# A change to a kernel

A Trainium2 kernel in Tile for eight cores. Each change is traced through the code before it is run; then its result is given, and at the end why.

## The inputs

From the reference program:

~~~python
kernel_name = 'mk_xattn_ffn_d1_seqx_r4_8832a4'
~~~

The reference program's inputs, by name, type and shape, before any split over the cores:

~~~text
x: bfloat16 [16, 128, 256]
ctx_1024: bfloat16 [16, 128, 256]
L0_xattn_w_q: bfloat16 [256, 256]
L0_xattn_b_q: bfloat16 [256]
L0_xattn_w_k: bfloat16 [256, 256]
L0_xattn_b_k: bfloat16 [256]
L0_xattn_w_v: bfloat16 [256, 256]
L0_xattn_b_v: bfloat16 [256]
L0_xattn_w_o: bfloat16 [256, 256]
L0_xattn_b_o: bfloat16 [256]
L0_ffn_W_fc: bfloat16 [1024, 256]
L0_ffn_W_proj: bfloat16 [256, 1024]
~~~

## The kernel

This version passes the check below.

~~~python
from contextlib import ExitStack
import concourse.tile as tile
from concourse import bass, mybir
from concourse.libnrt import (
    PhysicalAddress,
    get_dma_mask_from_physical,
    logical_to_physical_core_id,
)
CORES = 8
EPS = 1e-5
ALL = ("core_a", "core_b", "hbm")
def input_shard_spec():
    return {
        "x": (ALL, None, None), "ctx_1024": (ALL, None, None),
        "L0_ffn_W_fc": (ALL, None), "L0_ffn_W_proj": (None, ALL),
    }
def lif_thresholds(beta=0.9, steps=5):
    def count(y):
        mem, n = 0.0, 0
        for _ in range(steps):
            mem = beta * mem + y - (1.0 if mem > 1.0 else 0.0)
            n += mem > 1.0
        return n
    out = []
    for k in range(1, steps + 1):
        lo, hi = 0.0, 4.0
        for _ in range(80):
            mid = 0.5 * (lo + hi)
            lo, hi = (lo, mid) if count(mid) >= k else (mid, hi)
        out.append(lo)
    return out
def kernel(tc: tile.TileContext, ins: dict, outs: list) -> None:
    nc = tc.nc
    bf, f16, f32, i32 = mybir.dt.bfloat16, mybir.dt.float16, mybir.dt.float32, mybir.dt.int32
    Alu, Act = mybir.AluOpType, mybir.ActivationFunctionType
    P, D, H, F, NB = 128, 256, 16, 1024, 2
    S5 = 5.0
    out = outs[0]
    with (
        tc.sbuf_pool(name="const", bufs=1) as cp,
        tc.sbuf_pool(name="work", bufs=2) as wp,
        tc.psum_pool(name="psum", bufs=1) as ps,
    ):
        ring, taken = list(range(8)), [0]
        def bank(shape, dt=f32, at=None):
            if at is None:
                at = ring.pop(0)
                ring.append(at)
            taken[0] += 1
            return ps.tile(shape, dt, name=f"s{taken[0]}", offset=2048 * at)
        def vcopy(dst, src):
            nc.vector.tensor_copy(dst, src)
        def acopy(dst, src):
            nc.scalar.copy(dst, src)
        def mm(dst, lhsT, rhs, start=True, stop=True, **kw):
            nc.tensor.matmul(dst, lhsT=lhsT, rhs=rhs, start=start, stop=stop, **kw)
        with tc.manual_schedule(), ExitStack() as ctx_stack:
            def load(name, ap, shape):
                t = cp.tile(shape, bf, name=name)
                nc.sync.dma_start(out=t[:], in_=ap)
                return t
            def wload(n):
                return load(n, ins["L0_xattn_" + n][:, :].rearrange("(c p) d -> p c d", p=P), [P, 2, D])
            x = load("x_sb", ins["x"][:, :, :].rearrange("b s d -> s b d"), [P, NB, D])
            ctx = load("ctx_sb", ins["ctx_1024"][:, :, :].rearrange("b s d -> s b d"), [P, NB, D])
            wk, wq = wload("w_k"), wload("w_q")
            wfc = load("wfc", ins["L0_ffn_W_fc"][:, :], [P, 1, D])
            wpr = load("wpr", ins["L0_ffn_W_proj"][:, :].rearrange("(c p) f -> p c f", p=P), [P, 2, P])
            wv, wo = wload("w_v"), wload("w_o")
            bqk = cp.tile([P, D], bf, name="bqk")
            bv = cp.tile([P, D], bf, name="bv")
            bo = cp.tile([P, D], bf, name="bo")
            def bload(eng, t, i, n):
                eng.dma_start(out=t[i:i + 1, :], in_=ins["L0_xattn_" + n][:].unsqueeze(0))
            junk = cp.tile([P, D], bf, name="junk")
            nc.vector.memset(junk[:], 0.5)
            for t in (bqk, bv):
                nc.vector.memset(t[:].bitcast(mybir.dt.uint32), 0)
            ident = cp.tile([P, P], bf, name="ident")
            nc.gpsimd.memset(ident[:], 1.0)
            nc.gpsimd.affine_select(
                out=ident[:], in_=ident[:], pattern=[[1, P]], compare_op=Alu.is_equal,
                fill=0.0, base=0, channel_multiplier=-1,
            )
            pidx = cp.tile([P, 1], i32, name="pidx")
            nc.gpsimd.iota(pidx[:], pattern=[[0, 1]], base=0, channel_multiplier=1)
            bload(nc.gpsimd, bqk, 0, "b_k")
            bload(nc.gpsimd, bqk, 1, "b_q")
            bload(nc.gpsimd, bv, 0, "b_v")
            nc.gpsimd.dma_start(out=bo[:], in_=ins["L0_xattn_b_o"][:].unsqueeze(0).to_broadcast([P, D]))
            def warm(n, cols=D, at=None):
                wt = bank([P, D], at=at)
                for _ in range(n):
                    mm(wt[:, :cols], junk[:, :P], junk[:, :cols])
            warm(11)
            mhalf = cp.tile([P, 1], f32, name="mhalf")
            nc.vector.memset(mhalf[:], -0.5)
            V = cp.tile([P, NB, H + 2, 17], bf, name="V")
            nc.vector.memset(V[:, :, :, 16:17], 1.0)
            nc.vector.memset(V[:, :, H:, :], 1.0)
            pbit = cp.tile([P, 1], i32, name="pbit")
            nc.vector.tensor_scalar(pbit[:], pidx[:], 16, None, Alu.bitwise_and)
            mask = cp.tile([P, 2], f32, name="mask")
            nc.vector.tensor_scalar(mask[:, 1:2], pbit[:], 0.25 / 16, None, Alu.mult)
            nc.vector.tensor_scalar(mask[:, 0:1], mask[:, 1:2], -1.0, 0.25, Alu.mult, Alu.add)
            parity = cp.tile([P, 2], f32, name="parity")
            nc.vector.tensor_scalar(parity[:], mask[:], 4.0, None, Alu.mult)
            cen = cp.tile([P, 2, D], bf, name="cen")
            nc.vector.memset(cen[:], -1.0 / D)
            for c in range(2):
                nc.vector.tensor_scalar(cen[:, c, c * P:(c + 1) * P], ident[:], -1.0 / D, None, Alu.add)
            ident5 = cp.tile([P, P], bf, name="ident5")
            nc.vector.tensor_scalar(ident5[:], ident[:], S5, None, Alu.mult)
            wmine = cp.tile([P, 4, P], bf, name="wmine")
            wall = cp.tile([P, CORES, 4 * P], bf, name="wall")
            every = [cp.tile([P, CORES - 1, D], bf, name=f"every{b}") for b in range(NB)]
            cc = ctx_stack.enter_context(tc.collective(
                replica_groups=[list(range(CORES))], shared_outs=[t[:] for t in (wall, *every)], sems=1 + NB))
            stats = cp.tile([P, NB, 6], f32, name="stats")
            mv = cp.tile([P, NB, 2], f32, name="mv")
            rstd = cp.tile([P, NB], f32, name="rstd")
            xn = cp.tile([P, NB, D], bf, name="xn")
            xc = cp.tile([P, NB, D], bf, name="xc")
            for b in range(NB):
                nc.vector.bn_stats(stats[:, b, :], x[:, b, :])
                nc.vector.bn_aggr(mv[:, b, :], stats[:, b, :])
                nc.vector.tensor_scalar(rstd[:, b:b + 1], mv[:, b, 1:2], EPS, None, Alu.add)
                nc.gpsimd.tensor_tensor(rstd[:, b:b + 1], rstd[:, b:b + 1], mhalf[:], Alu.pow)
            def norm_apply(b):
                nc.vector.tensor_scalar(
                    xn[:, b, :], x[:, b, :], mv[:, b, 0:1], rstd[:, b:b + 1], Alu.subtract, Alu.mult
                )
            def transposed(dst, src, rs, cs, copy, at=None):
                pt = bank([P, len(cs), len(rs), P], bf, at)
                for i, c in enumerate(cs):
                    for j, r in enumerate(rs):
                        nc.tensor.transpose(pt[:, i, j, :], src[:, r, c * P:(c + 1) * P], ident[:])
                to = dst[:, cs[0]:cs[-1] + 1, rs[0] * P:(rs[-1] + 1) * P]
                if copy is None:
                    return lambda eng: eng(to, pt[:].rearrange("p c r q -> p c (r q)"))
                copy(to, pt[:].rearrange("p c r q -> p c (r q)"))
            def sq(name):
                return cp.tile([P, 2, D], bf, name=name)
            ctxT, xnT, wkT, wqT, wvT, woC = (
                sq(n) for n in ("ctxT", "xnT", "wkT", "wqT", "wvT", "woC"))
            K = cp.tile([P, 2, D], bf, name="K")
            Q = cp.tile([P, 2, 2, D], bf, name="Q")
            kept = {}
            def keep(name, b, shape, dt=bf):
                if (name, b) not in kept:
                    kept[name, b] = cp.tile(shape, dt, name=f"{name}{b}")
                return kept[name, b]
            def bsl(b):
                return slice(b * P, (b + 1) * P)
            def proj(pt, wT, actT, bias, b, c):
                mm(pt, bqk[:, c * P:(c + 1) * P], pick(bias), True, False)
                for k in range(2):
                    mm(pt, wT[:, k, c * P:(c + 1) * P], actT[:, k, bsl(b)], False, k == 1)
            def kproj(b, copy):
                kt = bank([P, 2, P])
                for c in range(2):
                    proj(kt[:, c, :], wkT, ctxT, 0, b, c)
                copy(K[:, :, bsl(b)], kt[:])
            def qproj(b, c, eng):
                qt = bank([P, P])
                proj(qt[:], wqT, xnT, 1, b, c)
                if eng == "v":
                    nc.vector.tensor_tensor(
                        Q[:, c, :, bsl(b)], qt[:].unsqueeze(1).to_broadcast([P, 2, P]),
                        mask[:].unsqueeze(2).to_broadcast([P, 2, P]), Alu.mult)
                else:
                    for i in range(2):
                        nc.scalar.mul(Q[:, c, i, bsl(b)], qt[:], mask[:, i:i + 1])
            def qproj_both(b):
                qt = bank([P, 2, P])
                for c in range(2):
                    proj(qt[:, c, :], wqT, xnT, 1, b, c)
                nc.vector.tensor_tensor(
                    Q[:, :, :, bsl(b)], qt[:].unsqueeze(2).to_broadcast([P, 2, 2, P]),
                    mask[:].unsqueeze(1).unsqueeze(3).to_broadcast([P, 2, 2, P]), Alu.mult)
            E = {}
            def scores(b, j):
                sc = bank([P, 2, 2, P])
                for c in range(2):
                    mm(sc[:, c, :, :], K[32 * j:32 * j + 32, c, bsl(b)], Q[32 * j:32 * j + 32, c, :, bsl(b)],
                       tile_position=(32 * j, 0))
                e = cp.tile([P, 2, 2, P], bf, name=f"e{b}{j}")
                nc.scalar.activation(e[:], sc[:], Act.Exp)
                E[b, j] = e
            def values():
                vt = bank([P, NB, D])
                for b in range(NB):
                    mm(vt[:, b, :], pick(0), bv[:], True, False)
                    for k in range(2):
                        mm(vt[:, b, :], ctxT[:, k, bsl(b)], wvT[:, k, :], False, k == 1)
                def scaled(b):
                    to, frm = V[:, b, 0:H, 0:16], vt[:, b, :].rearrange("p (h e) -> p h e", e=16)
                    if b:
                        nc.scalar.mul(to, frm, S5)
                    else:
                        nc.vector.tensor_scalar(to, frm, S5, None, Alu.mult)
                return scaled
            def pick(i):
                return ident[:, i:i + 1].to_broadcast([P, P])
            thetas = lif_thresholds()
            heads = cp.tile([P, 2, 8], bf, name="heads")
            for i, scale in enumerate((1.0 / 64, 1.0)):
                nc.gpsimd.memset(heads[:, i, :], scale)
            for base, step, sign in ((0, 16, -1), (15, 16, 1)):
                nc.gpsimd.affine_select(
                    out=heads[:], in_=heads[:], pattern=[[0, 2], [sign * step, 8]], compare_op=Alu.is_ge,
                    fill=0.0, base=base, channel_multiplier=-sign,
                )
            ones = cp.tile([P, 1], bf, name="ones")
            nc.gpsimd.memset(ones[:], 1.0)
            mean_w = cp.tile([P, 1], bf, name="mean_w")
            nc.gpsimd.memset(mean_w[:], 1.0 / D)
            transposed(ctxT, ctx, (0, 1), (0, 1), acopy)
            transposed(wkT, wk, (0, 1), (0, 1), acopy)
            norm_apply(0)
            transposed(wqT, wq, (0, 1), (0, 1), vcopy)
            transposed(xnT, xn, (0,), (0, 1), vcopy)
            norm_apply(1)
            kproj(0, acopy)
            bsum = cp.tile([P, 1], f32, name="bsum")
            mean = cp.tile([P, NB], f32, name="mean")
            xb = cp.tile([P, NB, D], f32, name="xb")
            nc.vector.reduce_sum(bsum[:], bo[:], axis=mybir.AxisListType.X)
            def add_bias(b):
                nc.gpsimd.tensor_tensor(xb[:, b, :], x[:, b, :], bo[:], Alu.add)
            def center(b):
                nc.gpsimd.tensor_tensor(
                    xc[:, b, :], xb[:, b, :], mean[:, b:b + 1].to_broadcast([P, D]), Alu.subtract)
            sqk = cp.tile([P, 2, D], bf, name="sqk")
            nc.gpsimd.tensor_tensor(sqk[:, :, bsl(0)], K[:, :, bsl(0)], K[:, :, bsl(0)], Alu.mult)
            nc.gpsimd.tensor_scalar(bsum[:], bsum[:], 1.0 / D, None, Alu.mult)
            nc.gpsimd.tensor_tensor(mean[:], mv[:, :, 0], bsum[:].to_broadcast([P, NB]), Alu.add)
            qproj(0, 0, "v")
            qproj(0, 1, "a")
            transposed(xnT, xn, (1,), (0, 1), vcopy)
            kproj(1, acopy)
            wmt = bank([P, 4, P], bf)
            for k in range(2):
                nc.tensor.transpose(wmt[:, k, :], wfc[:, 0, k * P:(k + 1) * P], ident[:])
                nc.tensor.transpose(wmt[:, 2 + k, :], wpr[:, k, :], ident[:])
            vcopy(wmine[:], wmt[:])
            transposed(wvT, wv, (0, 1), (0, 1), vcopy)
            inc = cc.remote_dma_broadcast_einops(
                wall[:], wmine[:].rearrange("p k f -> p (k f)"), remote_sem=cc.sems[0], repeat="R p f -> S p R f")
            cc.wait_inc(cc.sems[0], inc, acquire=[wall[:]])
            nc.gpsimd.tensor_tensor(sqk[:, :, bsl(1)], K[:, :, bsl(1)], K[:, :, bsl(1)], Alu.mult)
            for b in range(NB):
                add_bias(b)
                center(b)
            NORM_LIMIT = 8.0
            sqq0 = cp.tile([P, 2, 2, P], bf, name="sqq0")
            sqq1 = cp.tile([P, 2, P], bf, name="sqq1")
            nc.vector.tensor_tensor(sqq0[:], Q[:, :, :, bsl(0)], Q[:, :, :, bsl(0)], Alu.mult)
            for j in range(4):
                scores(0, j)
            qt = bank([P, 2, P])
            for c in range(2):
                proj(qt[:, c, :], wqT, xnT, 1, 1, c)
            q1 = cp.tile([P, 2, P], bf, name="q1")
            nc.vector.tensor_scalar(q1[:], qt[:], 0.25, None, Alu.mult)
            nc.vector.tensor_tensor(sqq1[:], q1[:], q1[:], Alu.mult)
            scale_values = values()
            scale_values(0)
            wct = bank([P, 2, D])
            def center_wo(k):
                for r in range(2):
                    mm(wct[:, k, :], wo[:, r, k * P:(k + 1) * P], cen[:, r, :], r == 0, r == 1)
            norms_ps = bank([P, 67])
            norms = norms_ps[:, :64].rearrange("p (a c b h) -> p a c b h", a=2, c=2, b=NB)
            def norms_k(b):
                for c in range(2):
                    mm(norms[:, 0, c, b, :], sqk[:, c, bsl(b)], heads[:, 0, :])
            norms_k(0)
            for c in range(2):
                for i in range(2):
                    mm(norms[:, 1, c, 0, :], sqq0[:, c, i, :], heads[:, 1, :], i == 0, i == 1)
            for k in range(2):
                for r in range(2):
                    mm(norms_ps[:, 64 + k:65 + k], wo[:, r, k * P:(k + 1) * P], mean_w[:], r == 0, r == 1)
            norms_k(1)
            for c in range(2):
                mm(norms[:, 1, c, 1, :], sqq1[:, c, :], heads[:, 1, :])
            center_wo(0)
            scale_values(1)
            within = cp.tile([P, 64], bf, name="within")
            counts = cp.tile([P, 1], bf, name="counts")
            count = cp.tile([1, 1], i32, name="count")
            wom = cp.tile([P, 2], bf, name="wom")
            nc.vector.tensor_scalar(
                within[:], norms_ps[:, :64], NORM_LIMIT, 0.0, Alu.is_le, Alu.add,
                accum_out=counts[:])
            for i in range(2):
                nc.vector.tensor_scalar(Q[:, :, i, bsl(1)], q1[:], parity[:, i:i + 1], None, Alu.mult)
            def safe_scores(b):
                for j in range(4):
                    sc = bank([P, 2, 2, P])
                    for c in range(2):
                        for i in range(2):
                            mm(sc[:, c, i, :], Q[32 * j:32 * j + 32, c, i, bsl(b)], K[32 * j:32 * j + 32, c, bsl(b)],
                               tile_position=(32 * j, 0))
                    top = wp.tile([P, 2, 2], f32, name="top")
                    nc.vector.reduce_max(top[:], sc[:], axis=mybir.AxisListType.X)
                    less = wp.tile([P, 2, 2, P], f32, name="less")
                    nc.vector.tensor_tensor(
                        less[:], sc[:], top[:].unsqueeze(3).to_broadcast([P, 2, 2, P]), Alu.subtract)
                    eb = wp.tile([P, 2, 2, P], bf, name="eb")
                    nc.scalar.activation(eb[:], less[:], Act.Exp)
                    et = bank([P, 2, 2, P], bf)
                    for c in range(2):
                        for i in range(2):
                            nc.tensor.transpose(et[:, c, i, :], eb[:, c, i, :], ident[:])
                    vcopy(E[b, j][:], et[:])
            fin = cp.tile([P, NB, D], bf, name="fin")
            atts, attTs, xcps, x2cs, x2s = {}, {}, {}, {}, {}
            rs, h2s, yss, inds, means = {}, {}, {}, {}, {}
            def weigh(b, half, at=None):
                at = bank([P, 2, 4, 3, 17], at=at)
                for jj in range(2):
                    j = 2 * half + jj
                    for c in range(2):
                        for i in range(2):
                            h = 8 * c + 2 * j + i
                            mm(at[:, c, 2 * jj + i], E[b, j][:, c, i, :], V[:, b, h:h + 3, :])
                return at[:, :, :, 0, :]
            def divide(b, half, at, between=lambda: None):
                att = atts[b] = keep("att", b, [P, 2, 2, 4, 16])
                rec = wp.tile([P, 2, 4], f32, name="rec")
                nc.vector.reciprocal(rec[:], at[:, :, :, 16])
                between()
                nc.vector.tensor_tensor(
                    att[:, :, half], at[:, :, :, 0:16], rec[:].unsqueeze(3).to_broadcast([P, 2, 4, 16]), Alu.mult)
            def attend(b, half, at=None):
                divide(b, half, weigh(b, half, at))
            def attend_T(b, copy):
                atp = bank([P, 2, P], bf)
                attf = atts[b][:].rearrange("p c n h e -> p (c n h e)")
                for k in range(2):
                    nc.tensor.transpose(atp[:, k, :], attf[:, k * P:(k + 1) * P], ident[:])
                attT = keep("attT", b, [P, 2, P])
                copy(attT[:], atp[:])
                attTs[b] = attT
            def center2_start(b):
                xcps[b] = [bank([P, P]) for _ in range(2)]
                for c in range(2):
                    cs = slice(c * P, (c + 1) * P)
                    mm(xcps[b][c][:], xc[:, b, cs], ident5[:], True, False)
            def center2(b, copies):
                x2c = wp.tile([P, 2, P], bf, name="x2c")
                for c in range(2):
                    for k in range(2):
                        mm(xcps[b][c][:], woC[:, k, c * P:(c + 1) * P], attTs[b][:, k, :], False, k == 1)
                    copies[c](x2c[:, c, :], xcps[b][c][:])
                x2cs[b] = x2c
            def variance(b):
                sqr = wp.tile([P, 2, P], bf, name="sqr")
                nc.gpsimd.tensor_tensor(sqr[:], x2cs[b][:], x2cs[b][:], Alu.mult)
                vb = bank([P, 2])
                for k in range(2):
                    mm(vb[:, 1:2], attTs[b][:, k, :], wom[:, k:k + 1], k == 0, k == 1)
                for c in range(2):
                    mm(vb[:, 0:1], sqr[:, c, :], mean_w[:], c == 0, c == 1)
                inv = wp.tile([P, 1], f32, name="inv")
                nc.vector.tensor_scalar(inv[:], vb[:, 0:1], EPS * S5 * S5, None, Alu.add)
                nc.vector.reciprocal(inv[:], inv[:])
                means[b] = wp.tile([P, 1], f32, name="mean2")
                nc.vector.tensor_scalar(means[b][:], vb[:, 1:2], 0.2, mean[:, b:b + 1], Alu.mult, Alu.add)
                return inv
            def residual(b, parts):
                for n in range(parts):
                    x2s[b, n] = bank([P, D // parts], at=X2[b] if n == 0 else ring.pop(0))
                    for c in range(n * 2 // parts, (n + 1) * 2 // parts):
                        lo = c * P - n * D // parts
                        mm(x2s[b, n][:, lo:lo + P], x2cs[b][:, c, :], ident[:], lo == 0, False)
            hidden_units = ((0, 3), (3, 6), (6, 8))
            def hidden(b, n, eng):
                lo, hi = hidden_units[n]
                if n == 0:
                    rs[b] = wp.tile([P, 8, P], bf, name="r")
                    h2s[b] = wp.tile([P, 8, P], bf, name="h2")
                hp = bank([P, hi - lo, P])
                for f in range(lo, hi):
                    for k in range(2):
                        mm(hp[:, f - lo, :], wall[:, f, k * P:(k + 1) * P], x2cs[b][:, k, :], k == 0, k == 1)
                if eng == "v":
                    nc.vector.tensor_scalar(rs[b][:, lo:hi, :], hp[:], 0.0, None, Alu.max)
                else:
                    nc.scalar.activation(rs[b][:, lo:hi, :], hp[:], Act.Relu)
            def square(b, n):
                lo, hi = hidden_units[n]
                nc.vector.tensor_tensor(h2s[b][:, lo:hi, :], rs[b][:, lo:hi, :], rs[b][:, lo:hi, :], Alu.mult)
            def drive(b, n, parts):
                lo, hi = n * D // parts, (n + 1) * D // parts
                y = bank([P, hi - lo])
                for f in range(8):
                    mm(y[:], h2s[b][:, f, :], wall[:, f, 2 * P + lo:2 * P + hi], f == 0, f == 7)
                yss[b, n] = y, lo, hi
            def drive_out(b, n, inv, eng):
                ps_y, lo, hi = yss[b, n]
                yss[b, n] = y = wp.tile([P, hi - lo], f16, name=f"y{b}{n}")
                if eng == "v":
                    nc.vector.tensor_scalar(y[:], ps_y[:], inv[:], None, Alu.mult)
                else:
                    nc.scalar.activation(y[:], ps_y[:], Act.Copy, scale=inv[:])
                inds[b, n] = wp.tile([P, 5, hi - lo], bf, name=f"ind{b}{n}"), lo, hi
            def spikes(b, n):
                for k, th in enumerate(lif_thresholds()):
                    nc.vector.tensor_scalar(inds[b, n][0][:, k, :], yss[b, n][:], th, None, Alu.is_gt)
            def add_spikes(b, n):
                ind, lo, hi = inds[b, n]
                for k in range(5):
                    mm(x2s[b, n][:], ident[:], ind[:, k, :], False, k == 4)
            def finish(b, n):
                _, lo, hi = inds[b, n]
                nc.vector.scalar_tensor_tensor(
                    fin[:, b, lo:hi], x2s[b, n][:], 0.2, means[b][:].to_broadcast([P, hi - lo]), Alu.mult, Alu.add)
            first = weigh(0, 0)
            mm(norms_ps[:1, 66:], counts[:], ones[:])
            center_wo(1)
            acopy(woC[:], wct[:])
            second = weigh(0, 1)
            vcopy(count[:], norms_ps[:1, 66:])
            divide(0, 0, first)
            divide(0, 1, second)
            for j in range(4):
                scores(1, j)
            vcopy(wom[:], norms_ps[:, 64:66])
            X2 = ring[1], ring[0]
            del ring[:2]
            engines = [mybir.EngineType.PE, mybir.EngineType.Activation, mybir.EngineType.DVE]
            n_within = nc.values_load(count[:], engines=engines)
            with tc.If(n_within != 64 * P, preferred_fallthrough_block=False):
                for b in range(NB):
                    safe_scores(b)
                attend(0, 0)
                attend(0, 1)
            attend_T(0, vcopy)
            center2_start(0)
            warm(3, at=X2[1])
            center2(0, (vcopy, acopy))
            attend(1, 0, X2[0])
            attend(1, 1)
            hidden(0, 0, "a")
            hidden(0, 1, "a")
            attend_T(1, vcopy)
            hidden(0, 2, "a")
            center2_start(1)
            square(0, 0)
            square(0, 1)
            center2(1, (acopy, acopy))
            square(0, 2)
            residual(0, 1)
            t0 = variance(0)
            drive(0, 0, 1)
            drive_out(0, 0, t0, "a")
            spikes(0, 0)
            hidden(1, 0, "a")
            hidden(1, 1, "a")
            hidden(1, 2, "a")
            for n in range(3):
                square(1, n)
            residual(1, 2)
            t1 = variance(1)
            add_spikes(0, 0)
            finish(0, 0)
            drive(1, 0, 2)
            drive_out(1, 0, t1, "a")
            spikes(1, 0)
            drive(1, 1, 2)
            drive_out(1, 1, t1, "a")
            spikes(1, 1)
            add_spikes(1, 0)
            add_spikes(1, 1)
            finish(1, 0)
            finish(1, 1)
            dst = out[:, :, :].rearrange("(r b) s d -> s b r d", b=NB)
            for arm in tc.SwitchCoreId([mybir.EngineType.Pool, mybir.EngineType.SP], n=128):
                rank = arm.logical % CORES
                node = arm.logical - rank
                to = PhysicalAddress.from_phys(logical_to_physical_core_id(node))
                if rank == 0:
                    cc.wait_entry_barrier(synchronizes=[e[:] for e in every])
                    total = 0
                    for r in range(1, CORES):
                        frm = logical_to_physical_core_id(node + r)
                        total += bin(get_dma_mask_from_physical(frm, to.phys)).count("1")
                for b in range(NB):
                    if rank:
                        cc.remote_dma(
                            every[b][:, rank - 1, :], fin[:, b, :], remote_sem=cc.sems[1 + b],
                            pid=to.pnc, routing_id=to.rid,
                            dma_engine_mask=get_dma_mask_from_physical(arm.pa.phys, to.phys),
                        )
                    else:
                        nc.sync.dma_start(out=dst[:, b, 0, :], in_=fin[:, b, :])
                        cc.wait_inc(cc.sems[1 + b], total, acquire=[every[b][:]])
                        nc.sync.dma_start(out=dst[:, b, 1:, :], in_=every[b][:])
~~~

## The check

Each version is built for the chip and then run in the instruction-level simulator with its race detector on. The run must end, and the outputs must be finite and agree with the reference within bounds. A version can fail by a data race, a semaphore race, a deadlock, NaN or inf, wrong values, a read of memory that it has not written, or a refusal by the build. The simulator fills memory that was never written with NaN and refuses most reads of bytes that still belong to an earlier tile. Tile gives a tile its slot at its first write; tiles of one tag take their slots in the order in which the code first writes them, while other ready work may be reordered; a deadlock over slots is found when the kernel is built.

## Change 1, to the kernel above

~~~diff
--- before.py
+++ after.py
@@ -195,10 +195,7 @@
                         mm(vt[:, b, :], ctxT[:, k, bsl(b)], wvT[:, k, :], False, k == 1)
                 def scaled(b):
                     to, frm = V[:, b, 0:H, 0:16], vt[:, b, :].rearrange("p (h e) -> p h e", e=16)
-                    if b:
-                        nc.scalar.mul(to, frm, S5)
-                    else:
-                        nc.vector.tensor_scalar(to, frm, S5, None, Alu.mult)
+                    nc.vector.tensor_scalar(to, frm, S5, None, Alu.mult)
                 return scaled
             def pick(i):
                 return ident[:, i:i + 1].to_broadcast([P, P])
@@ -286,7 +283,6 @@
             for c in range(2):
                 mm(norms[:, 1, c, 1, :], sqq1[:, c, :], heads[:, 1, :])
             center_wo(0)
-            scale_values(1)
             within = cp.tile([P, 64], bf, name="within")
             counts = cp.tile([P, 1], bf, name="counts")
             count = cp.tile([1, 1], i32, name="count")
@@ -426,11 +422,12 @@
             vcopy(count[:], norms_ps[:1, 66:])
             divide(0, 0, first)
             divide(0, 1, second)
+            ring[:] = ring[:3] + [ring[6], ring[4], ring[5], ring[7], ring[3]]
             for j in range(4):
                 scores(1, j)
             vcopy(wom[:], norms_ps[:, 64:66])
             X2 = ring[1], ring[0]
-            del ring[:2]
+            ring[:] = ring[2:3] + ring[4:] + ring[3:4]
             engines = [mybir.EngineType.PE, mybir.EngineType.Activation, mybir.EngineType.DVE]
             n_within = nc.values_load(count[:], engines=engines)
             with tc.If(n_within != 64 * P, preferred_fallthrough_block=False):
@@ -439,9 +436,10 @@
                 attend(0, 0)
                 attend(0, 1)
             attend_T(0, vcopy)
+            scale_values(1)
             center2_start(0)
             warm(3, at=X2[1])
-            center2(0, (vcopy, acopy))
+            center2(0, (vcopy, vcopy))
             attend(1, 0, X2[0])
             attend(1, 1)
             hidden(0, 0, "a")
~~~

### Trace

1. Hunks in order.
 - `scaled(b)`: both batches now use `nc.vector.tensor_scalar`, from `vt` (PSUM) to `V` (SBUF).
 - `scale_values(1)` is removed after `center_wo(0)`.
 - `ring[:] = ring[:3] + [...]` is inserted before `scores(1, j)`, and `del ring[:2]` becomes a second permutation. Both move PSUM banks.
 - `scale_values(1)` reappears after `attend_T(0, vcopy)`, which is after the `tc.If`.
 - `center2(0, ...)` copies both halves on VectorE.
 No semaphore, shape or tag changes.

2. Legality of the new operands. `tensor_scalar` reads one PSUM tensor, fp32, and writes bf16 to SBUF; the batch 0 call has the same form. `vcopy(x2c[:, 1, :], xcps[0][1][:])` also goes PSUM to SBUF. The Trainium skill's PSUM page allows VectorE at most one PSUM tensor input, and each has one. Both are legal.

3. Banks up to the first permutation. `bank()` pops the front and appends it.
 - Calls 0 to 11 (`warm` to the `wvT` transpose) take 0..7, 0, 1, 2, 3.
 - `scores(0, 0..3)` take 4, 5, 6, 7; `qt` takes 0; `vt` in `values()` takes 1; `wct` takes 2; `norms_ps` takes 3.
 - `first` takes 4 and `second` takes 5.
 The ring is then [6,7,0,1,2,3,4,5].

4. The permutations. The first gives [6,7,0] + [4,2,3,5,1]. `scores(1, 0..3)` take 6, 7, 0, 4, leaving [2,3,5,1,6,7,0,4]. `X2 = ring[1], ring[0]` is (3, 2). The second gives [5] + [6,7,0,4] + [1] = [5,6,7,0,4,1]. Six banks remain, with 2 and 3 reserved: no bank is lost or doubled.

5. Does `scores(1, 3)` destroy `first` in bank 4? `divide(0, 0, first)` holds the last reads of it and stands before `scores(1, j)`. Its release needs only earlier instructions, so no loss there. Bank 1 was evidently skipped so that `vt` stays live.

6. Straight path after the If. `attend_T(0)` takes 5. `scale_values(1)` reads bank 1. `center2_start(0)` takes 6, 7; `attend(1, 0, X2[0])` takes 3; `attend(1, 1)` takes 0; `hidden(0, 0)` takes 4; `hidden(0, 1)` takes 1. That reuse of bank 1 follows the last read of `vt`. `V[:, 1]` is written before `weigh(1, ...)` reads it. At the end, `residual(1, 2)` takes 2 and pops 0, `variance(1)` takes 4, and the two `drive` calls take 1 and 5; each earlier tile has had its last reader by then.

7. Does anything inside the `tc.If` use bank 1 while `vt` is live? `safe_scores` calls `bank` twice per j. For b = 0: j = 0 gives `sc` 5 and `et` 6; j = 1 gives `sc` 7 and `et` 0; j = 2 gives `sc` 4 and `et` 1. So `nc.tensor.transpose(et[:, c, i, :], ...)` for b = 0, j = 2 is a first write into bank 1. The If makes 16 + 2 = 18 calls, three trips around six banks, so bank 1 is taken again later, lastly by `attend(0, 1)`; the ring leaves the If unchanged.

8. Who still needs `vt` there? `scale_values(1)` reads `vt[:, 1, :]`, and it is traced after the whole If. Before the change both reads of `vt` stood ahead of the If, so bank 1 was free in it. Now the `et` tile needs the bank that `vt` owns, and the release of `vt` depends on all its accessors, including one after the If. The If is scheduled as a discrete unit, and `tc.manual_schedule()` is the surrounding order, so the later VectorE read cannot be moved ahead of the branch.

9. Does it matter that the branch may never be taken? `n_within != 64 * P` is a runtime value, but the If body is traced and given slots at build whatever the data. The wait of `et` on `vt` and the position of `scale_values(1)` behind the If form a cycle: bank 1 waits for the read, and the read waits for the If.

10. Remaining places. `attend(0, ...)` inside the If reads only `V[:, 0]`, scaled earlier. `center2(0)` loses only a ScalarE copy; `x2c` is still fully written before `hidden` reads it. No remote semaphore is touched.

11. Ranking. The certain fault is the live `vt` in bank 1 across an If whose body allocates bank 1; it is met at build as a slot deadlock. Were fixed-offset tiles not held until release, an untaken branch could let the version run correctly, since the straight path is clean. A build-time deadlock is the forecast.

Verdict before the run: it deadlocks (chance of passing: 17 in 100).

### Result

The version deadlocked.

~~~text
concourse.bass_interp.DeadlockException: Deadlock detected!
Tile s32_455 (needed by I-409, BassTileConditionalBlock from kernel.py::433) is waiting for a slot of tag 'offset=2048 bytes=2048 bufs=1 align_bytes=32' of pool 'psum' (bufs=1); all of that tag's slots are held by s18_319.
If the tiles on a line above must be live at the same time, raise bufs= for their tag or give some of them another tag.
If tiles on the same bytes must be live at the same time, give one of them other bytes, for example with offset= or a larger ring window.
Core 0, ins I-571, InstMatmult from kernel.py::339 deadlocked waiting for instruction I-569, InstTensorTensor from kernel.py::331 to complete in instruction I-571
Core 0, ins I-571, InstMatmult from kernel.py::339 deadlocked waiting for instruction I-557, InstTensorTensor from kernel.py::331 to complete in instruction I-571
Core 0, ins I-571, InstMatmult from kernel.py::339 deadlocked waiting for instruction I-409, BassTileConditionalBlock from kernel.py::433 to start in instruction I-571
Core 0, ins I-571, InstMatmult from kernel.py::339 deadlocked waiting for instruction I-513, InstMatmult from kernel.py::56 to start in instruction I-571
Core 0, ins I-572, InstMatmult from kernel.py::339 deadlocked waiting for instruction I-571, InstMatmult from kernel.py::339 to start in instruction I-572
Core 0, ins I-572, InstMatmult from kernel.py::339 deadlocked waiting for instruction I-513, InstMatmult from kernel.py::56 to start in instruction I-572
Core 0, ins I-574, InstTensorCopy from kernel.py::52 deadlocked waiting for instruction I-571, InstMatmult from kernel.py::339 to complete in instruction I-574
Core 0, ins I-574, InstTensorCopy from kernel.py::52 deadlocked waiting for instruction I-572, InstMatmult 
~~~

## Trying a fix

Steps 7 to 9 found it. `s32_455`, needed by block `I-409`, is the `et` of b = 0, j = 2; holder `s18_319` is `vt`, at offset 2048, bank 1. This repair withholds bank 1 until `scale_values(1)`, which keeps its late place.

~~~diff
--- before.py
+++ after.py
@@ -428,5 +428,5 @@
             vcopy(wom[:], norms_ps[:, 64:66])
             X2 = ring[1], ring[0]
-            ring[:] = ring[2:3] + ring[4:] + ring[3:4]
+            ring[:] = ring[2:3] + ring[4:]
             engines = [mybir.EngineType.PE, mybir.EngineType.Activation, mybir.EngineType.DVE]
             n_within = nc.values_load(count[:], engines=engines)
@@ -436,4 +436,5 @@
                 attend(0, 0)
                 attend(0, 1)
+            ring[:] = ring[2:] + ring[:2] + [1]
             attend_T(0, vcopy)
             scale_values(1)
~~~

The If now cycles through banks 5, 6, 7, 0, 4 and never asks for bank 1. Its 18 calls leave [0,4,5,6,7]; the added line restores [5,6,7,0,4,1], the straight path that step 6 traced. The new risk is an earlier reuse inside the If, but each tile there has had its last reader before its bank returns. A second hidden fault in the straight path is the remaining doubt. Chance of passing: 92 in 100.

The patched version passed the check.

The run confirms that no slot deadlock is left and that the straight path, with its banks as step 6 traced them, passes; it was not run on a chip. It does not show whether the If body was executed, nor test either line alone. The patch cures the fault and keeps the late `scale_values(1)` and both VectorE copies. It gives up one bank inside the If, where a bank now returns after five calls instead of six.

## Why change 1 failed

The rule that decides the case is shown by the message: a slot held by a live tile is not given to another, even for a branch that the data may never take. The If is placed as one block, so it needs every bank that its body takes, while a read traced behind it has not yet released its own. The message shows that the read had not gone ahead of the If, since `s18_319` still held the slot. That `tc.manual_schedule()` keeps it behind is likely, but its ordering is not printed.

In the original kernel `scale_values(1)` stood before the If, which freed bank 1.

On a chip. The build stops while the instructions are being ordered, so no program exists and nothing reaches a chip.

The trace in hindsight. Steps 7 and 8 decided it: step 7 by its bank arithmetic, which holds, and step 8 by naming the read of `vt` that is traced after the If.

The bank counts of steps 3, 4, 6 and 7 recount correctly, including the 18 calls inside the If. The patched version relies on them: its second added line gives the straight path the ring of step 4 again.

Step 10 is false in "reads only `V[:, 0]`": `weigh` also reads `E[b, j]`, which `safe_scores` writes before. It changes nothing.

Step 1 is false in "No semaphore, shape or tag changes": the message prints a PSUM tile's tag as its offset, so a permutation that moves a tile to another bank, as it moves the tile of `scores(1, 3)` from bank 1 to bank 4, changes its tag.

Step 8 rested on a guess about how `tc.manual_schedule()` orders the read, and step 9 on slots being given to a branch that may never be taken. The message settles the second, and it closes step 11's doubt whether fixed-offset tiles are held.

To carry over. When a tile written before a `tc.If` is still read after it, follow the slots, here the bank ring, through the whole If body and check that no tile there needs the slot still held, even if the branch is rarely taken.
